# A change to a kernel

A Trainium2 kernel in raw Bass. Each change is traced through the code before it is run; then its result is given, and at the end why.

## The inputs

The reference program's inputs, by name, type and shape:

~~~text
x: float32 [2, 128, 256]
ctx_1024: float32 [2, 2048, 128]
mask_BxS2_bf1: bool [2, 2048]
L0_xattn_Wq: float32 [256, 2048]
L0_xattn_Wk: float32 [128, 1024]
L0_xattn_Wv: float32 [128, 1024]
L0_xattn_Wo: float32 [2048, 256]
L0_attn_W_in: float32 [256, 512]
L0_attn_conv_w: float32 [256, 256, 4]
L0_attn_conv_b: float32 [256]
L0_attn_W_x: float32 [256, 160]
L0_attn_W_dt: float32 [128, 256]
L0_attn_b_dt: float32 [256]
L0_attn_A_log: float32 [256, 16]
L0_attn_D: float32 [256]
L0_attn_W_out: float32 [256, 256]
L0_ffn_w1: float32 [1024, 256]
L0_ffn_w2: float32 [256, 1024]
L1_xattn_Wq: float32 [256, 256]
L1_xattn_bq: float32 [256]
L1_xattn_Wk: float32 [128, 256]
L1_xattn_bk: float32 [256]
L1_xattn_Wv: float32 [128, 256]
L1_xattn_bv: float32 [256]
L1_xattn_Wkv_dca: float32 [128, 512]
L1_xattn_bkv_dca: float32 [512]
L1_xattn_qn_w: float32 [16]
L1_xattn_qn_b: float32 [16]
L1_xattn_kn_w: float32 [16]
L1_xattn_kn_b: float32 [16]
L1_xattn_kn_dca_w: float32 [16]
L1_xattn_kn_dca_b: float32 [16]
L1_xattn_Wo: float32 [256, 256]
L1_xattn_bo: float32 [256]
L1_attn_qkv: float32 [256, 768]
L1_attn_o_proj: float32 [256, 256]
L1_attn_gamma: float32 [256]
L1_attn_beta: float32 [256]
L1_ffn_gate_W_packed: int32 [2048, 128]
L1_ffn_gate_scales: float32 [2048, 8]
L1_ffn_up_W_packed: int32 [2048, 128]
L1_ffn_up_scales: float32 [2048, 8]
L1_ffn_down_W_packed: int32 [256, 1024]
L1_ffn_down_scales: float32 [256, 64]
L2_xattn_Wq: float32 [256, 2048]
L2_xattn_Wk: float32 [128, 1024]
L2_xattn_Wv: float32 [128, 1024]
L2_xattn_Wo: float32 [2048, 256]
L2_attn_q_w: float32 [256, 256]
L2_attn_q_b: float32 [256]
L2_attn_k_w: float32 [256, 256]
L2_attn_k_b: float32 [256]
L2_attn_v_w: float32 [256, 256]
L2_attn_v_b: float32 [256]
L2_attn_o_w: float32 [256, 256]
L2_attn_o_b: float32 [256]
L2_attn_q_norm_gamma: float32 [16]
L2_attn_q_norm_beta: float32 [16]
L2_attn_k_norm_gamma: float32 [16]
L2_attn_k_norm_beta: float32 [16]
L2_ffn_norm_w: float32 [256]
L2_ffn_router_w: float32 [32, 256]
L2_ffn_w1: float32 [32, 256, 256]
L2_ffn_w2: float32 [32, 128, 256]
L2_ffn_sg: float32 [256, 256]
L2_ffn_su: float32 [256, 256]
L2_ffn_sd: float32 [256, 256]
L3_xattn_Wq: float32 [256, 2048]
L3_xattn_Wk: float32 [128, 1024]
L3_xattn_Wv: float32 [128, 1024]
L3_xattn_Wo: float32 [2048, 256]
L3_attn_in_proj_w: float32 [1288, 256]
L3_attn_out_proj_w: float32 [256, 512]
L3_attn_D: float32 [8]
L3_attn_dt_bias: float32 [8]
L3_attn_A_log: float32 [8]
L3_attn_bnorm_w: float32 [128]
L3_attn_cnorm_w: float32 [128]
L3_attn_ln_w: float32 [256]
L3_attn_ln_b: float32 [256]
L3_ffn_gate_w: float32 [8, 256]
L3_ffn_w13: float32 [8, 512, 256]
L3_ffn_w2: float32 [8, 256, 256]
L3_ffn_sw1: float32 [256, 256]
L3_ffn_sw2: float32 [256, 256]
L3_ffn_sw3: float32 [256, 256]
L3_ffn_expert_bias: float32 [8]
~~~

## The kernel

This version passes the check below. Parts that the changes do not touch are left out, as marked.

~~~python
from collections import namedtuple
from contextlib import ExitStack
import numpy as np
import concourse.bass as bass
from concourse import mybir
from concourse.alu_op_type import AluOpType as ALU
ACT = mybir.ActivationFunctionType
AX_X = mybir.AxisListType.X
F32 = mybir.dt.float32
BF16 = mybir.dt.bfloat16
F16 = mybir.dt.float16
I32 = mybir.dt.int32
U8 = mybir.dt.uint8
P = 128
B = 2
D = 256
DC = D // P
T = B * P
CTX = 2048
CD = 128
KT = CTX // P
# ... lines 22 to 27 left out
def semaphores(nc, stack, prefix, names, numbers=None):
    names = names.split()
    assert numbers is None or len(names) <= len(numbers), (prefix, len(names))
# ... lines 31 to 42 left out
def begin(nc, stack, dram):
# ... lines 44 to 65 left out
    k.ctx = sb("ctx", [P, 2, B * KT, CD], F16)
    k.ctxT = sb("ctxT", [P, 2, B, CTX], F16)
    k.arena = [sb(f"arena{i}", [P, ARENA]) for i in range(2)]
    k.ps = stack.enter_context(nc.psum_tensor("ps", [P, 8, 512], F32))
    k.psh = k.ps[:].rearrange("p a n -> p (a n)").bitcast(F16).rearrange("p (a n) -> p a n", a=8)
    k.psi = k.ps[:].rearrange("p a n -> p (a n)").bitcast(I32).rearrange("p (a n) -> p a n", a=8)
    k.g = semaphores(nc, stack, "g", "x_loaded first_w0 first_w1 mask_loaded keys_loaded0 keys_loaded1 values_loaded0 values_loaded1 "
                               "keys_high0 keys_high1 keys_low0 keys_low1 values_high0 values_high1 values_low const_id const_zero const_ones const_copied "
                               "var_ready std_ready xn_ready xnT_psum xnT_ready dve_chain act_chain pool_chain "
# ... lines 75 to 79 left out
    k.dve_n = k.act_n = k.pool_n = 0
# ... lines 81 to 85 left out
        last = k.nc.vector.bn_stats(k.stats[:, b, :], x[:, b, :])
    chain(last)
    for b in range(B):
        last = k.nc.vector.bn_aggr(k.mv[:, b, :], k.stats[:, b, :])
    chain(last)
def ln_vector(k, dve, x, out, eps, n):
    nc, g = k.nc, k.g
    chain = Chain(dve, g.dve_chain, k.dve_n)
# ... lines 94 to 98 left out
        last = nc.vector.tensor_scalar(out[:, b, :], x[:, b, :], k.mv[:, b, 0:1], k.rstd[:, 0, b:b + 1],
                                       ALU.subtract, ALU.mult)
    last.then_inc(g.xn_ready, 1)
    k.dve_n = chain.n
# ... lines 103 to 105 left out
def ln_twice_vector(k, dve, x, once, twice, eps, n):
    nc, g = k.nc, k.g
    chain = Chain(dve, g.dve_chain, k.dve_n)
# ... lines 109 to 122 left out
    k.dve_n = chain.n
# ... lines 124 to 126 left out
def keep_busy(k, bank, count, data=None):
    for _ in range(count):
        k.nc.tensor.matmul(k.ps[:, bank, :], k.identh[:], k.ctxT[:, 0, 0, 0:512] if data is None else data,
                           start=True, stop=True)
def xT_tensor(k, pe, src, bank, n, cols=None):
    pe.wait_ge(k.g.xn_ready, n + 1)
    for c in range(DC):
        for b in range(B):
            part = src[:, b, c * P:(c + 1) * P] if cols is None else src[:, b, c:D:DC]
            last = k.nc.tensor.transpose(k.ps[:, bank, c * T + b * P:c * T + (b + 1) * P], part, k.ident[:])
    last.then_inc(k.g.xnT_psum, 1)
def xT_scalar(k, act, dst, bank):
    act.wait_ge(k.g.xnT_psum, k.xt + 1)
    k.nc.scalar.copy(dst.rearrange("p c t -> p (c t)"), k.ps[:, bank, :]).then_inc(k.g.xnT_ready, 1)
def load(k, sp, slot, names):
    sem = (k.g.w_loaded0, k.g.w_loaded1)[slot]
    at = 0
# ... lines 144 to 168 left out
    at, out = 0, []
# ... lines 170 to 179 left out
XH, XG, HD = 16, 8, 128
GW = 2 * DC * HD + HD + HD + 2 * D
# ... lines 182 to 184 left out
XPUP = 16384.0
ASC = 16.0
DEEP = 5
BODY = 4
UNITS = 2 * BODY
PRIMED = 3
LASTI = XH // BODY - 1
def iterations(eng, body):
    body(0, True, False)
    with eng.Fori(1, LASTI) as i:
        body(i, False, False)
    body(LASTI, False, True)
def unit(i, u, final):
    return (i, u) if u < UNITS else None if final else (i + 1, u - UNITS)
def xattn_layer(k, name, slot, loaded, stage_loads):
    nc, g = k.nc, k.g
    n = k.ln
    ps = k.ps
    wdram = k.dram[f"{name}_w"]
    opening = name == "L0_xattn"
    experts = {"L2_xattn": 0, "L3_xattn": 4}.get(name)
    if experts == 0:
        k.coded0 = k.stack.enter_context(nc.sbuf_tensor("coded0", [P, WE], BF16))
    with ExitStack() as stack:
        def sb(nm, shape, dt=F32):
            return stack.enter_context(nc.sbuf_tensor(f"{name}_{nm}", shape, dt))
        s = semaphores(nc, stack, name, "wq0 wq1 wv0 wv1 out_done qT_psum qT_ready qk_psum qk_high qk_ready s_ready "
                 "s_read0 s_read1 p_ready r_raw r_ready p_high p_low t_hi0 t_hi1 t_lo0 t_lo1 mixed_hi mixed_lo "
                 "oT_ready oh_psum oh_ready mask_ready last_psum last_hi last_lo0 last_lo1", k.turns[slot])
# ... lines 214 to 220 left out
        pt = k.arena[slot][:, 2 * GW:2 * GW + 2 * CTX].bitcast(F16)\
            .rearrange("p (s a t q) -> p s a t q", s=2, t=KT, a=2)
# ... lines 223 to 230 left out
        if experts is not None:
            weigh = Weigh(sb("round", [P, WE]), sb("exp", [P, FE // 2, WE // BLK]), sb("inv", [P, FE // 2, WE // BLK]))
        oT = sb("oT", [P, T])
        oh = sb("oh", [P, T])
        wq = [w[:, i, 0:2 * DC * HD].rearrange("p (h c d) -> p h c d", h=2, c=DC) for i in range(2)]
        wkT = [w[:, i, 512:640] for i in range(2)]
        wv = [w[:, i, 640:768] for i in range(2)]
        wo = [w[:, i, 768:768 + 2 * D].rearrange("p (h d) -> p h d", h=2) for i in range(2)]
# ... lines 239 to 243 left out
        O = [ps[:, 4 + h, 0:T] for h in range(2)]
        TAIL = [ps[:, 4 + h, T:2 * T] for h in range(2)]
        TURNED = [k.psh[:, at, :].rearrange("p (t q) -> p t q", q=P) for at in range(4)]
        PREP = ps[:, 6, :]
        OUT = ps[:, 7, :]
        def rows_of(part, b):
            return k.ctx[:, part, b * KT:(b + 1) * KT, :].rearrange("p t f -> p (t f)")
        def head_before(i, u, first):
            return None if u % 2 or (first and u == 0) else (i, u // 2 - 1) if u else (i - 1, BODY - 1)
        def projected(i, u, final):
            return None if final or u not in (2, 6) else (i + 1, u // 4)
        def split(i, u, final):
            return None if final or u not in (3, 7) else (i + 1, u // 4)
        with nc.Block() as block:
            @block.sync
            def _(sp):
# ... lines 260 to 265 left out
                def turn_high(i, u, early):
                    sp.wait_ge(s.p_high, 2 * (UNITS * i + u) + 2)
                    if not early:
                        sp.wait_ge(s.mixed_hi, UNITS * i + u - 1)
                    sp.dma_start_transpose(pt[:, u % 2, 0, :, :], pp[:, u % 2, 0, :]).then_inc(t_hi[u % 2], 16)
                def turn_low(i, u, early):
                    sp.wait_ge(s.p_low, 2 * (UNITS * i + u) + 2)
                    if not early:
                        sp.wait_ge(s.mixed_lo, UNITS * i + u - 1)
                    sp.dma_start_transpose(pt[:, u % 2, 1, :, :], pp[:, u % 2, 1, :]).then_inc(t_lo[u % 2], 16)
                if not opening:
                    stage_loads(sp)
                def body(i, first, final):
                    for u in range(UNITS):
                        early = first and u < 2
                        if u == 0 and not final:
                            sp.wait_ge(s.qk_psum, 2 * i + 1)
                            load_q(i + 1, 0)
                        if u == 4 and not final:
                            sp.wait_ge(s.qk_psum, 2 * i + 2)
                            load_q(i + 1, 1)
                        if u == 3 and not first:
                            sp.wait_ge(s.out_done, BODY * i)
                            load_v(i, 1)
                        if u == 7 and not final:
                            sp.wait_ge(s.out_done, BODY * i + 2)
                            load_v(i + 1, 0)
                        if not (final and u == UNITS - 1):
                            turn_high(i, u, early)
                            turn_low(i, u, early)
                        if experts == 0 and u == 5 and i < 2:
                            load_experts(k, sp, 2 + i, 2 + i)
                for i in range(XH // BODY):
                    body(i, i == 0, i == LASTI)
# ... lines 300 to 305 left out
            def _(pe):
                nc.tensor.matmul(OUT, k.ident[:], k.zeros[:], start=True, stop=True, skip_group_check=True)
# ... lines 308 to 312 left out
                def q_project(i, j, first):
# ... lines 314 to 321 left out
                    for h in range(2):
                        for c in range(DC):
                            last = nc.tensor.matmul(PREP[:, h * T:(h + 1) * T], wq[j][:, h, c, :], k.xnT[:, c, :],
                                                    start=(c == 0), stop=(c == DC - 1))
                    last.then_inc(s.qT_psum, 1)
                def qk_project(i, j):
                    pe.wait_ge(s.qT_ready, 2 * i + j + 1)
                    nc.tensor.matmul(PREP, wkT[j], qT[:].rearrange("p h t -> p (h t)"),
                                     start=True, stop=True).then_inc(s.qk_psum, 1)
                def scores(i, u, first, fresh=False):
                    h, b = u // 2, u % 2
                    pe.wait_ge(s.qk_ready, 2 * i + h // 2 + 1)
                    for at in range(4):
                        if at % 2 == 0 and not first:
                            pe.wait_ge(s_read[at // 2], UNITS * i + u)
                        if at % 2 == 0 and opening and fresh:
                            pe.wait_ge((g.keys_low0, g.keys_low1)[u], at // 2 + 1)
                        for a, (qp, cp) in enumerate(PARTS):
                            last = nc.tensor.matmul(ps[:, at, :], qk[:, h // 2, qp, h % 2, b * P:(b + 1) * P],
                                                    k.ctxT[:, cp, b, at * 512:(at + 1) * 512],
# ... lines 342 to 344 left out
                def mix_high(i, u, first):
                    h, b = u // 2 % 2, u % 2
                    pe.wait_ge(t_hi[b], 16 * (BODY * i + u // 2) + 16)
                    if opening and first and u < 2:
                        pe.wait_ge(g.values_low, u + 1)
                    for kt in range(KT):
                        for cp in range(2):
                            last = nc.tensor.matmul(O[h][:, b * P:(b + 1) * P], k.ctx[:, cp, b * KT + kt, :],
                                                    pt[:, b, 0, kt, :], start=(kt == 0 and cp == 0), stop=False,
                                                    skip_group_check=True)
                    last.then_inc(s.mixed_hi, 1)
                def mix_low(i, u):
                    h, b = u // 2 % 2, u % 2
                    pe.wait_ge(t_lo[b], 16 * (BODY * i + u // 2) + 16)
                    for kt in range(KT):
                        last = nc.tensor.matmul(O[h][:, b * P:(b + 1) * P], k.ctx[:, 0, b * KT + kt, :],
                                                pt[:, b, 1, kt, :], start=False, stop=(kt == KT - 1),
                                                skip_group_check=True)
                    last.then_inc(s.mixed_lo, 1)
                def turn_last(part):
                    done = (s.p_high, s.p_low)[part]
                    for half in range(2):
                        pe.wait_ge(done, 2 * XH * B - 1 + half)
                        for t in range(KT // 2):
                            at = (half * KT // 2 + t) * P
                            last = nc.tensor.transpose(TURNED[2 * part + half][:, t, :],
                                                       pp[:, 1, part, at:at + P], k.identh[:])
                        last.then_inc(s.last_psum, 1)
                def mix_last(part):
                    for half in range(2):
                        if part:
                            pe.wait_ge((s.last_lo0, s.last_lo1)[half], 1)
                        else:
                            pe.wait_ge(s.last_hi, half + 1)
                        for kt in range(half * KT // 2, (half + 1) * KT // 2):
                            for cp in range(2 - part):
                                last = nc.tensor.matmul(O[1][:, P:2 * P], k.ctx[:, cp, KT + kt, :], pt[:, 1, part, kt, :],
                                                        start=(kt == 0 and cp == 0 and part == 0),
                                                        stop=(kt == KT - 1 and part == 1), skip_group_check=True)
                    last.then_inc((s.mixed_hi, s.mixed_lo)[part], 1)
                def tail_values(i, h, first):
                    if h % 2 == 0 and not first:
                        pe.wait_ge(wv_sem[h // 2], 16 * i)
                    pe.wait_ge(s.oT_ready, BODY * i + h + 1)
                    nc.tensor.matmul(TAIL[h % 2], wv[h // 2], oT[:], start=True, stop=True).then_inc(s.oh_psum, 1)
                def tail_out(i, h):
                    pe.wait_ge(s.oh_ready, BODY * i + h + 1)
                    for b in range(B):
                        last = nc.tensor.matmul(OUT[:, b * D:(b + 1) * D], oh[:, b * P:(b + 1) * P],
# ... lines 394 to 406 stand in the diff
                        if group:
                            q_project(*group, False)
                        if ahead:
                            scores(*ahead, False)
# ... lines 411 to 417 stand in the diff
                q_project(0, 0, True)
                keep_busy(k, 1, 2, still)
                qk_project(0, 0)
                keep_busy(k, 1, 7, still)
                scores(0, 0, True, True)
                scores(0, 1, False, True)
                q_project(0, 1, True)
# ... lines 425 to 435 stand in the diff
                xT_scalar(k, act, k.xnT, 0)
                nc.scalar.activation(unused[:], k.zero[:], ACT.Exp, bias=k.zero[:])
                def q_copy(i, j):
                    act.wait_ge(s.qT_psum, 2 * i + j + 1)
                    nc.scalar.copy(qT[:].rearrange("p h t -> p (h t)"), PREP).then_inc(s.qT_ready, 1)
                def qk_high(i, j):
                    act.wait_ge(s.qk_psum, 2 * i + j + 1)
                    nc.scalar.mul(qk[:, j, 0, :, :].rearrange("p h t -> p (h t)"), PREP, QUP)\
                        .then_inc(s.qk_high, 1)
                def probs(i, u):
                    act.wait_ge(s.s_read1, UNITS * i + u + 1)
                    nc.scalar.activation(sm[:, u % 2, :], sm[:, u % 2, :], ACT.Exp, bias=mx[:, u % 2, 1:2],
                                         scale=-1.0, accum_out=rs[:, u % 2:u % 2 + 1]).then_inc(s.p_ready, 1)
                def weight(i, u):
                    act.wait_ge(s.r_raw, UNITS * i + u + 1)
                    nc.scalar.mul(rr[:, u % 2:u % 2 + 1], raw[:, u % 2:u % 2 + 1], anyone[:, u % 2:u % 2 + 1])\
                        .then_inc(s.r_ready, 1)
                def p_high(i, u, half, early):
                    at = slice(half * CTX // 2, (half + 1) * CTX // 2)
                    if half == 0:
                        act.wait_ge(s.r_ready, UNITS * i + u + 1)
                        if not early:
                            act.wait_ge(t_hi[u % 2], 16 * (BODY * i + u // 2))
                    nc.scalar.mul(pp[:, u % 2, 0, at], sm[:, u % 2, at], rr[:, u % 2:u % 2 + 1]).then_inc(s.p_high, 1)
                def mixed_copy(i, h):
                    act.wait_ge(s.mixed_lo, UNITS * i + 2 * h + 2)
                    nc.scalar.mul(oT[:], O[h % 2], 1.0 / XPUP).then_inc(s.oT_ready, 1)
                def values_copy(i, h, early):
                    act.wait_ge(s.oh_psum, BODY * i + h + 1)
# ... lines 465 to 470 stand in the diff
                        group, parts = projected(i, u, final), split(i, u, final)
                        if ahead:
                            probs(*ahead)
                        if head:
                            mixed_copy(*head)
                        if parts:
                            qk_high(*parts)
                        if ahead:
                            weight(*ahead)
                            p_high(*ahead, 0, False)
# ... lines 481 to 493 stand in the diff
                    act.wait_ge(g.keys_loaded1, 16)
                    for half in range(2):
                        at = slice(half * CTX // 2, (half + 1) * CTX // 2)
                        nc.scalar.copy(k.ctxT[:, 0, 1, at], raw_context(k, 1)[0][:, at]).then_inc(g.keys_high1, 1)
                    act.wait_ge(g.values_loaded0, 16)
                    nc.scalar.copy(rows_of(0, 0), raw_context(k, 0)[1]).then_inc(g.values_high0, 1)
                for u in range(2):
                    probs(0, u)
                    if u:
                        qk_high(0, 1)
                    else:
                        act.wait_ge(s.mask_ready, 3)
                    weight(0, u)
                    p_high(0, u, 0, True)
                    p_high(0, u, 1, True)
# ... lines 509 to 519 stand in the diff
                    constants_pool(k, pool)
                    for half in range(2):
                        at = slice(half * CTX // 2, (half + 1) * CTX // 2)
                        pool.wait_ge(g.keys_high1, half + 1)
                        nc.gpsimd.tensor_tensor(k.ctxT[:, 1, 1, at], raw_context(k, 1)[0][:, at], k.ctxT[:, 0, 1, at],
                                                ALU.subtract).then_inc(g.keys_low1, 1)
                    pool.wait_ge(g.values_high0, 1)
                    nc.gpsimd.tensor_tensor(rows_of(1, 0), raw_context(k, 0)[1], rows_of(0, 0), ALU.subtract)\
# ... lines 528 to 533 left out
                if experts is not None:
                    experts_pool(k, pool, weigh, experts)
            @block.vector
            def _(dve):
# ... lines 538 to 545 left out
                def any_key():
                    nc.vector.tensor_reduce(anyone[:], mask32, AX_X, ALU.max).then_inc(s.mask_ready, 1)
                    dve.wait_ge(s.mask_ready, 2)
                    nc.vector.tensor_scalar(anyone[:], anyone[:], 0.0, XPUP, ALU.is_gt, ALU.mult).then_inc(s.mask_ready, 1)
                def q_low(i, j):
                    dve.wait_ge(s.qk_high, 2 * i + j + 1)
                    nc.vector.scalar_tensor_tensor(qk[:, j, 1, :, :].rearrange("p h t -> p (h t)"), PREP, QUP,
                                                   qk[:, j, 0, :, :].rearrange("p h t -> p (h t)"),
                                                   ALU.mult, ALU.subtract).then_inc(s.qk_ready, 1)
                def maxima(i, u, half, early):
                    b = u % 2
                    dve.wait_ge(s.s_ready, 2 * (UNITS * i + u) + half + 1)
                    if half == 0 and not early:
                        dve.wait_ge(s.p_low, 2 * (UNITS * i + u - 1))
                    if half:
                        dve.wait_ge(s.s_read0, UNITS * i + u + 1)
# ... lines 562 to 568 left out
                def invert(i, u):
                    dve.wait_ge(s.p_ready, UNITS * i + u + 1)
                    nc.vector.reciprocal(raw[:, u % 2:u % 2 + 1], rs[:, u % 2:u % 2 + 1]).then_inc(s.r_raw, 1)
                def p_low(i, u, half, early):
                    at = slice(half * CTX // 2, (half + 1) * CTX // 2)
                    dve.wait_ge(s.p_high, 2 * (UNITS * i + u) + half + 1)
                    if half == 0 and not early:
                        dve.wait_ge(t_lo[u % 2], 16 * (BODY * i + u // 2))
                    nc.vector.scalar_tensor_tensor(pp[:, u % 2, 1, at], sm[:, u % 2, at], rr[:, u % 2:u % 2 + 1],
                                                   pp[:, u % 2, 0, at], ALU.mult, ALU.subtract).then_inc(s.p_low, 1)
                def body(i, first, final):
                    for u in range(UNITS):
                        ahead, after, parts = unit(i, u + 2, final), unit(i, u + 3, final), split(i, u, final)
                        if ahead:
                            invert(*ahead)
                        if after:
                            maxima(*after, 0, False)
                            maxima(*after, 1, False)
                        if ahead:
                            p_low(*ahead, 0, False)
# ... lines 589 to 598 stand in the diff
                    nc.vector.tensor_tensor(k.ctxT[:, 1, 0, at], raw_context(k, 0)[0][:, at], k.ctxT[:, 0, 0, at],
                                            ALU.subtract).then_inc(g.keys_low0, 1)
                if opening:
                    dve.wait_ge(g.keys_loaded0, 16)
                    for half in range(2):
                        at = slice(half * CTX // 2, (half + 1) * CTX // 2)
                        nc.vector.tensor_copy(k.ctxT[:, 0, 0, at], raw_context(k, 0)[0][:, at]).then_inc(g.keys_high0, 1)
# ... lines 606 to 622 left out
                p_low(0, 1, 0, True)
                p_low(0, 1, 1, True)
                if experts is None:
                    iterations(dve, body)
                else:
                    for i in range(LASTI + 1):
                        body(i, i == 0, i == LASTI)
# ... lines 630 to 639 stand in the diff
MN, MK, MR = 16, 4, 128
A_LOG_CAP = 80.0
LOG1P_SWITCH = 2.0 ** -9
def mamba_layer(k, name, slot, loaded, stage_loads):
    nc, g, ps, n = k.nc, k.g, k.ps, k.ln
    NHALF = MN // 2
    COPIES = 3 * 2 * MN
# ... lines 647 to 650 left out
    with ExitStack() as stack:
# ... lines 652 to 677 left out
        with nc.Block() as block:
# ... lines 679 to 693 left out
            def _(pe):
# ... lines 695 to 758 left out
                for b in range(B):
                    nc.tensor.matmul(ps[:, 4 + b, 0:D], z[:, 0, b * P:(b + 1) * P], w_out[:, 0, :],
                                     start=True, stop=False, skip_group_check=True)
                    for c in range(DC):
                        nc.tensor.matmul(ps[:, 4 + b, c * P:(c + 1) * P], xs[:, c, b * P:(b + 1) * P], k.ident[:],
                                         start=False, stop=False, skip_group_check=True)
                pe.wait_ge(s.gated, 2)
                for b in range(B):
                    nc.tensor.matmul(ps[:, 4 + b, 0:D], z[:, 1, b * P:(b + 1) * P], w_out[:, 1, :],
                                     start=False, stop=True, skip_group_check=True).then_inc(s.out_psum, 1)
            @block.scalar
            def _(act):
# ... lines 771 to 778 left out
                for c in range(DC):
                    last = nc.scalar.copy(xcp[:, c, :, MK - 1:],
# ... lines 781 to 793 left out
                nc.scalar.copy(dr, ps[:, 3, 0:T]).then_inc(s.dr_ready, 1)
# ... lines 795 to 813 left out
            def _(dve):
                ln_vector(k, dve, k.x, k.xn, LN_EPS, n)
                chain = Chain(dve, g.dve_chain, k.dve_n)
# ... lines 817 to 890 left out
                k.dve_n = chain.n
# ... lines 892 to 904 left out
def bit_layer(k, name, slot, loaded, stage_loads):
    nc, g, ps, n = k.nc, k.g, k.ps, k.ln
# ... lines 907 to 909 left out
    with ExitStack() as stack:
# ... lines 911 to 928 left out
        with nc.Block() as block:
# ... lines 930 to 969 left out
            def _(act):
# ... lines 971 to 982 left out
                nc.scalar.copy(flat(xqT[:]), psb[:, 1, 0:DC * T]).then_inc(s.xqT_ready, 1)
# ... lines 984 to 992 left out
                for b in range(B):
                    act.wait_ge(s.hqT_psum, b + 1)
                    for half in range(2):
                        at = slice(half * FC // 2, (half + 1) * FC // 2)
                        nc.scalar.copy(hqT[:, at, b * P:(b + 1) * P], c3(psb[:, 6 + b, 0:FH], FC)[:, at, :])\
                            .then_inc(s.hqT_ready, 1)
            @block.vector
            def _(dve):
# ... lines 1001 to 1003 left out
                chain = Chain(dve, g.dve_chain, k.dve_n)
# ... lines 1005 to 1030 left out
                k.dve_n = chain.n
    k.ln += 1
CS = 1.0 / 16.0
def causal_layer(k, name, slot, loaded, stage_loads):
    nc, g, ps, n = k.nc, k.g, k.ps, k.ln
    qkv, wo, gamma, beta = pieces(k, slot, (DC * 3 * D, DC * D, DC, DC))
    qkv, wo = c3(qkv, DC), c3(wo, DC)
    with ExitStack() as stack:
# ... lines 1039 to 1048 left out
        oT = sb("oT", [P, DC, T])
# ... lines 1050 to 1052 left out
        with nc.Block() as block:
# ... lines 1054 to 1057 left out
            def _(pe):
# ... lines 1059 to 1081 left out
                for b in range(B):
                    tok = slice(b * P, (b + 1) * P)
# ... lines 1084 to 1102 left out
                for b in range(B):
                    for c in range(DC):
                        last = nc.tensor.matmul(ps[:, 7, b * D:(b + 1) * D], oT[:, c, b * P:(b + 1) * P], wo[:, c, :],
# ... lines 1106 to 1108 left out
            def _(act):
# ... lines 1110 to 1117 left out
                nc.scalar.copy(flat(qkT[:, 1, :, :]), ps[:, 2, :]).then_inc(s.q_ready, 1)
                act.wait_ge(s.v_psum, 1)
                nc.scalar.copy(flat(v[:]), ps[:, 3, :]).then_inc(s.v_ready, 1)
# ... lines 1121 to 1126 left out
                nc.scalar.copy(flat(pT[:]), ps[:, 5, 0:T]).then_inc(s.pT_ready, 1)
                act.wait_ge(s.o_psum, 1)
                nc.scalar.copy(flat(oT[:]), ps[:, 6, :]).then_inc(s.o_ready, 1)
            @block.vector
            def _(dve):
                ln_twice_vector(k, dve, k.x, k.xn, y, LN_EPS, n)
                chain = Chain(dve, g.dve_chain, k.dve_n)
# ... lines 1134 to 1149 left out
                k.dve_n = chain.n
# ... lines 1151 to 1156 left out
def fp4_layer(k, name, slot, loaded, stage_loads):
    nc, g, ps, n = k.nc, k.g, k.ps, k.ln
# ... lines 1159 to 1165 left out
    with ExitStack() as stack:
# ... lines 1167 to 1175 left out
        with nc.Block() as block:
# ... lines 1177 to 1204 left out
            def _(act):
                ln_scalar(k, act, n)
                def spread(i):
                    act.wait_ge(s.a_ready, i + 1)
                    at, width = parts[i]
                    nc.scalar.mul(ints[:, at:at + width], ints[:, at:at + width], 4097.0).then_inc(s.z_ready, 1)
# ... lines 1211 to 1222 left out
            def _(dve):
# ... lines 1224 to 1231 left out
                chain = Chain(dve, g.dve_chain, k.dve_n)
# ... lines 1233 to 1270 left out
                k.dve_n = chain.n
# ... lines 1272 to 1280 left out
def heads_layer(k, name, slot, loaded, stage_loads):
    nc, g, ps, n = k.nc, k.g, k.ps, k.ln
    wq, wk, wv, wo, cols, bq, bk, bv, bo = pieces(k, slot, (DC * D,) * 4 + (4,) + (D,) * 4)
    wq, wk, wv, wo = (c3(w, DC) for w in (wq, wk, wv, wo))
    GROUPS = B * NH // 4
    with ExitStack() as stack:
        def sb(nm, shape, dt=F32):
            return stack.enter_context(nc.sbuf_tensor(f"{name}_{nm}", shape, dt))
        s = semaphores(nc, stack, name, "q_psum v_psum v_ready h_ready sub_ready sq_ready var_ready std_ready qk_ready qkT_psum qT_ready "
                 "km_ready s_psum p_cent p_exp pT_psum pT_ready o_psum o_ready oT_psum oT_ready out_psum", k.turns[slot])
# ... lines 1291 to 1302 left out
        oT = sb("oT", [P, DC, T])
        with nc.Block() as block:
# ... lines 1305 to 1308 left out
            def _(pe):
# ... lines 1310 to 1320 left out
                for b in range(B):
                    for c in range(DC):
                        last = nc.tensor.matmul(ps[:, 3, b * D:(b + 1) * D], k.xnT[:, c, b * P:(b + 1) * P],
                                                wv[:, c, :], start=(c == 0), stop=(c == DC - 1))
# ... lines 1325 to 1375 left out
                pe.wait_ge(s.oT_ready, 1)
                for b in range(B):
                    for c in range(DC):
                        last = nc.tensor.matmul(ps[:, 5, b * D:(b + 1) * D], oT[:, c, b * P:(b + 1) * P], wo[:, c, :],
# ... lines 1380 to 1382 left out
            def _(act):
# ... lines 1384 to 1405 left out
                for u in range(GROUPS):
# ... lines 1407 to 1412 left out
                    nc.scalar.copy(flat(pT[:, u % 2, :, :]), ps[:, 1 + u % 2, :]).then_inc(s.pT_ready, 1)
# ... lines 1414 to 1421 left out
                nc.scalar.copy(flat(oT[:]), ps[:, 4, :]).then_inc(s.oT_ready, 1)
            @block.vector
            def _(dve):
                ln_vector(k, dve, k.x, k.xn, LN_EPS, n)
                chain = Chain(dve, g.dve_chain, k.dve_n)
# ... lines 1427 to 1482 left out
                k.dve_n = chain.n
# ... lines 1484 to 1490 left out
def moe_layer(k, name, slot, loaded, stage_loads):
    nc, g, ps, n = k.nc, k.g, k.ps, k.ln
# ... lines 1493 to 1495 left out
    with ExitStack() as stack:
# ... lines 1497 to 1522 left out
        def w13(e, part):
            return parts[:, e % DEEP, part, 0:UP].rearrange("p (c n) -> p c n", c=DC)
# ... lines 1525 to 1528 left out
        with nc.Block() as block:
# ... lines 1530 to 1585 left out
            def _(act):
                def w_high(e):
# ... lines 1588 to 1590 left out
                    nc.scalar.mul(parts[:, e % DEEP, 0, :], ring[:, e % RING, :], QUP).then_inc(s.w_high, 1)
                def w2_scale(e):
                    if e >= 2:
                        act.wait_ge(s.w2_low, e - 1)
                    nc.scalar.mul(w2s[:, e % 2, :], ring[:, e % RING, UP:], QUP).then_inc(s.w2_scaled, 1)
# ... lines 1596 to 1601 left out
                def act_high(e):
# ... lines 1603 to 1605 left out
                    nc.scalar.copy(ap[:, e % 3, 0, :], av[:, e % 3, :]).then_inc(s.a_high, 1)
# ... lines 1607 to 1615 left out
                nc.scalar.copy(flat(hT[:]), ps[:, 0, :]).then_inc(s.hT_ready, 1)
                nc.scalar.copy(flat(hTp[:, 0, :, :]), ps[:, 0, :]).then_inc(s.hT_high, 1)
# ... lines 1618 to 1641 left out
            def _(dve):
                ln_vector(k, dve, k.x, k.xn, LN_EPS, n)
                chain = Chain(dve, g.dve_chain, k.dve_n)
# ... lines 1645 to 1731 left out
                k.dve_n = chain.n
# ... lines 1733 to 1736 left out
QTP_AT = KNT_AT - 12 * T
V_AT = 4616
def fine_xattn_layer(k, name, slot, loaded, stage_loads):
    nc, g, ps, n = k.nc, k.g, k.ps, k.ln
    pieces_ = pieces(k, slot, (DC * D, 2 * D, 2 * D, DC * D, 4 * D, 6, D, 2 * D, 2 * D, D))
    wq, wkv, wdca, wo, wod, cols, bq, bkv, bdca, bo = pieces_
    wq, wo, wod = c3(wq, DC), c3(wo, DC), c3(wod, 4)
    v = k.arena[slot][:, V_AT:V_AT + B * KT * D].bitcast(F16)\
        .rearrange("p (t h s d) -> p t h s d", t=B * KT, h=NH, s=2)
    scr = k.arena[slot][:, V_AT + B * KT * D:]
    GROUPS = B * KT // FGR
    UN = NH * B
    wkv_h, bkv_h = (w.rearrange("p (h e) -> p h e", h=NH) for w in (wkv, bkv))
    with ExitStack() as stack:
        def sb(nm, shape, dt=F32):
            return stack.enter_context(nc.sbuf_tensor(f"{name}_{nm}", shape, dt))
        s = semaphores(nc, stack, name, "wc_ready b_high b_masked b_ready w_high w_low k_low v_low p_high p_low "
# ... lines 1754 to 1757 left out
                 "s_ready s_read0 s_read1 m_ready p_ready r_raw r_ready t_hi0 t_hi1 t_lo0 t_lo1 mixed_hi mixed_lo "
                 "oT_ready out_psum", k.turns[slot])
# ... lines 1760 to 1763 left out
        oT = other[:, QTP_AT + 8 * T:QTP_AT + 12 * T].rearrange("p (c t) -> p c t", c=4)
        sm = sb("sm", [P, 2, CTX])
        pp = sb("pp", [P, 2, 2, CTX], F16)
        pt = sb("pt", [P, 2, 2, KT, P], F16)
# ... lines 1768 to 1777 left out
        smf, ptf = sm[:].rearrange("p a n -> p (a n)"), pt[:].rearrange("p s a t q -> p (s a t q)").bitcast(F32)
# ... lines 1779 to 1806 left out
        O = [ps[:, 4 + c % 2, c // 2 * T:(c // 2 + 1) * T] for c in range(4)]
        KEYS = [ps[:, 4 + i, :].rearrange("p (c t) -> p c t", c=DC) for i in range(2)]
        OUT = ps[:, 7, :]
        with nc.Block() as block:
            @block.sync
            def _(sp):
                stage_loads(sp)
                for u in range(UN):
                    sp.wait_ge(s.p_high, 2 * u + 2)
                    if u >= 2:
                        sp.wait_ge(s.mixed_hi, u - 1)
                    sp.dma_start_transpose(pt[:, u % 2, 0, :, :], pp[:, u % 2, 0, :]).then_inc(t_hi[u % 2], 16)
                    sp.wait_ge(s.p_low, 2 * u + 2)
                    if u >= 2:
                        sp.wait_ge(s.mixed_lo, u - 1)
                    sp.dma_start_transpose(pt[:, u % 2, 1, :, :], pp[:, u % 2, 1, :]).then_inc(t_lo[u % 2], 16)
            @block.gpsimd
            def _(pool):
# ... lines 1825 to 1836 left out
                for gi in range(GROUPS):
# ... lines 1838 to 1840 left out
                    at = slice(tile % KT * P, (tile % KT + FGR) * P)
                    nc.gpsimd.tensor_tensor(knT[:, 1, :, tile // KT, at], knf[:, gi % 2, :, :],
                                            knT[:, 0, :, tile // KT, at], ALU.subtract).then_inc(s.k_low, 1)
# ... lines 1844 to 1850 left out
            def _(pe):
                wait_weights(k, pe, slot, loaded)
                def products(gi):
                    if gi >= 2:
                        pe.wait_ge(s.kn_ready, gi - 1)
                    for t in range(FGR):
                        tile = FGR * gi + t
                        for a, (cp, wpart) in enumerate(PARTS):
                            nc.tensor.matmul(ps[:, 2 * (gi % 2) + t, :],
                                             k.ctxT[:, cp, tile // KT, tile % KT * P:(tile % KT + 1) * P],
# ... lines 1861 to 1888 left out
                for gi in range(GROUPS):
# ... lines 1890 to 1908 left out
                    if gi == 7:
                        pe.wait_ge(s.w_low, 2)
                        pe.wait_ge(s.qT_ready, 2)
                        for b in range(B):
                            for a, (cp, wpart) in enumerate(PARTS):
# ... lines 1914 to 1943 left out
                def mix(u, part):
                    h, b = u // 2, u % 2
                    pe.wait_ge((t_hi, t_lo)[part][b], 16 * (u // 2) + 16)
# ... lines 1947 to 1952 left out
                    last.then_inc((s.mixed_hi, s.mixed_lo)[part], 1)
                def out(c):
                    pe.wait_ge(s.oT_ready, c + 1)
# ... lines 1956 to 2003 left out
            def _(act):
# ... lines 2005 to 2067 left out
                def chunk(c):
                    act.wait_ge(s.mixed_lo, 8 * c + 8)
                    nc.scalar.mul(oT[:, c, :], O[c], 1.0 / XPUP).then_inc(s.oT_ready, 1)
# ... lines 2071 to 2075 left out
                nc.scalar.copy(pdT.rearrange("p b c q -> p (b c q)"), ps[:, 6, :]).then_inc(s.dpT_ready, 1)
                probs(1)
                p_high(1)
                for u in range(UN):
# ... lines 2080 to 2082 left out
                    if u == 1:
                        act.wait_ge(s.do_psum, 1)
                        nc.scalar.copy(flat(odT), ps[:, 6, :]).then_inc(s.do_ready, 1)
# ... lines 2086 to 2089 left out
            def _(dve):
# ... lines 2091 to 2228 left out
                def invert(u):
                    mine = slice(u % 2, u % 2 + 1)
                    dve.wait_ge(s.p_ready, u + 1)
                    nc.vector.tensor_scalar(raw[:, mine], rs[:, mine], 1.0 / XPUP, None, ALU.mult).then_inc(s.r_raw, 1)
# ... lines 2233 to 2283 left out
def ssd_layer(k, name, slot, loaded, stage_loads):
    nc, g, ps, n = k.nc, k.g, k.ps, k.ln
# ... lines 2286 to 2289 left out
    with ExitStack() as stack:
# ... lines 2291 to 2320 left out
        with nc.Block() as block:
# ... lines 2322 to 2398 left out
            def _(act):
# ... lines 2400 to 2410 left out
                for b in range(B):
                    act.wait_ge(s.x_psum, b + 1)
                    nc.scalar.copy(xv[:, b, :], ps[:, 3 + b, :]).then_inc(s.x_ready, 1)
# ... lines 2414 to 2512 left out
FE, FTOP = 8, 2
BLK = 32
NB = D // BLK
WE = 6 * D
SPARE, RAW_MIDDLE, RAW_LAST, TURNED = 10752, 4096, 4608, 2048
# ... lines 2518 to 2534 left out
    at = SPARE + (e - 1 if e < 4 else e - 4) * WE // 2
# ... lines 2536 to 2541 left out
def expert_exponents(k, dve, w, e):
    nc, g = k.nc, k.g
    dve.wait_ge(g.raw_loaded, 16 * e + 16)
    ex = w.exp[:, e % 4, :]
    nc.vector.tensor_reduce(ex, raw_expert(k, e).rearrange("p (n k) -> p n k", k=BLK), AX_X, ALU.max,
                            apply_absolute_value=True).then_inc(g.w_exp, 1)
    dve.wait_ge(g.w_exp, 2 * e + 1)
    nc.vector.tensor_scalar(ex.bitcast(I32), ex.bitcast(I32), EXPONENT, None, ALU.bitwise_and).then_inc(g.w_exp, 1)
def expert_rounds(k, dve, w, e):
    dve.wait_ge(k.g.w_scaled, 2 * e + 2)
    if e:
        dve.wait_ge(k.g.w_coded, 2 * e)
    k.nc.vector.tensor_scalar(w.round[:].bitcast(I32), raw_expert(k, e).bitcast(I32), EXPONENT, None, ALU.bitwise_and)\
        .then_inc(k.g.w_bits, 1)
# ... lines 2556 to 2558 left out
    half = WE // 2
# ... lines 2560 to 2594 left out
def fp8_layer(k, name, slot, loaded, stage_loads):
    nc, g, ps, n = k.nc, k.g, k.ps, k.ln
# ... lines 2597 to 2599 left out
    with ExitStack() as stack:
# ... lines 2601 to 2637 left out
        with nc.Block() as block:
# ... lines 2639 to 2642 left out
            def _(pe):
# ... lines 2644 to 2694 left out
                pe.wait_ge(g.w_turned, 16 * FE)
# ... lines 2696 to 2728 left out
            def _(act):
# ... lines 2730 to 2743 left out
                def copy_piece(i):
                    act.wait_ge(s.pieces, i + 1)
                    nc.scalar.copy(piece_to(i), piece_bank(i)).then_inc(s.pieces_act, 1)
# ... lines 2747 to 2756 left out
                nc.scalar.copy(flat(hT[:]), ps[:, 7, :]).then_inc(s.shT_ready, 1)
# ... lines 2758 to 2876 left out
def setup_block(k):
    nc, g = k.nc, k.g
    w = k.dram["L0_xattn_w"]
    with nc.Block() as block:
        @block.sync
        def _(sp):
# ... lines 2883 to 2890 left out
            sp.dma_start(raw_context(k, 0)[1], k.dram["ctx"][:, 0:CTX]).then_inc(g.values_loaded0, 16)
            head_weights(1, g.first_w1)
            sp.dma_start(raw_context(k, 1)[1], k.dram["ctx"][:, CTX:2 * CTX]).then_inc(g.values_loaded1, 16)
# ... lines 2894 to 2951 left out
        for at, (build, name, _) in enumerate(plan):
# ... lines 2953 to 2963 left out
def lay_xattn(a, pre):
    wq = a[pre + "Wq"].reshape(DC, P, XG, 2, HD).transpose(2, 1, 3, 0, 4).reshape(XG, P, -1)
    wk = a[pre + "Wk"].reshape(CD, XG, HD).transpose(1, 2, 0)
    wv = a[pre + "Wv"].reshape(CD, XG, HD).transpose(1, 0, 2)
    wo = a[pre + "Wo"].reshape(XG, 2, HD, D).transpose(0, 2, 1, 3).reshape(XG, P, -1)
# ... lines 2969 to 2996 left out
    both = [np.concatenate([rows(w1[e]), w2[e]], axis=1) for e in range(ME)]
# ... lines 2998 to 3033 left out
~~~

## The check

Each version is built for the chip and then run in the instruction-level simulator with its race detector on. The run must end, and the outputs must be finite and agree with the reference within bounds. A version can fail by a data race, a semaphore race, a deadlock, NaN or inf, wrong values, a read of memory that it has not written, or a refusal by the build. The simulator fills memory that was never written with NaN and refuses most reads of bytes that still belong to an earlier tile. The race detector takes semaphore waits and drains, with what follows from them, as order. Queue order serves between TensorE's matmuls and transposes, except in the row-tile case below; on another engine it does not order a compute instruction's write after an earlier compute instruction's read, whatever the distance. It also counts as data races, when nothing orders them, two engines on one PSUM bank and 32-partition quadrant, reads included; two matmuls from different row tiles of one tiling mode into one bank and quadrant; and two Pool instructions in which different Q7 cores both read or both write the same 16 partitions, the cores being counted from each operand's start partition. A wait on an engine's compute instruction covers its earlier compute instructions. Most reads of SBUF or PSUM bytes last written under another tensor's name are refused, padding included.

## Change 1, to the kernel above

~~~diff
--- before.py
+++ after.py
@@ -394,13 +394,24 @@
                                                 wo[h // 2][:, h % 2, :], start=False, stop=True,
                                                 skip_group_check=True)
                     last.then_inc(s.out_done, 1)
+                def values_last(b):
+                    pe.wait_ge(s.oT_ready, XH + b)
+                    at = slice(b * P, (b + 1) * P)
+                    nc.tensor.matmul(TAIL[1][:, at], wv[1], oT[:, at], start=True, stop=True).then_inc(s.oh_psum, 1)
+                def out_last(b):
+                    pe.wait_ge(s.oh_ready, XH + b)
+                    nc.tensor.matmul(OUT[:, b * D:(b + 1) * D], oh[:, b * P:(b + 1) * P], wo[1][:, 1, :], start=False,
+                                     stop=True, skip_group_check=True).then_inc(s.out_done, 1)
                 def body(i, first, final):
                     for u in range(UNITS):
                         ahead, group, head = unit(i, u + 3, final), projected(i, u, final), head_before(i, u, first)
                         mixed = head_before(i, u - 1, first)
                         if final and u == UNITS - 1:
+                            mix_last(0)
                             tail_out(*mixed)
                             break
+                        if final and u == UNITS - 2:
+                            turn_last(0)
                         mix_high(i, u, first)
                         if mixed:
                             tail_out(*mixed)
@@ -411,7 +422,7 @@
                         if head:
                             tail_values(*head, first)
                         if final and u == UNITS - 2:
-                            turn_last(0)
+                            turn_last(1)
                         mix_low(i, u)
                         if group:
                             qk_project(*group)
@@ -425,11 +436,11 @@
                 scores(0, 2, False)
                 qk_project(0, 1)
                 iterations(pe, body)
-                turn_last(1)
-                mix_last(0)
+                values_last(0)
                 mix_last(1)
-                tail_values(LASTI, BODY - 1, False)
-                tail_out(LASTI, BODY - 1)
+                out_last(0)
+                values_last(1)
+                out_last(1)
             @block.scalar
             def _(act):
                 ln_scalar(k, act, n)
@@ -465,6 +476,20 @@
                     if not early:
                         act.wait_ge(s.out_done, BODY * i + h)
                     nc.scalar.copy(oh[:], TAIL[h % 2]).then_inc(s.oh_ready, 1)
+                def last_copy(part, half):
+                    act.wait_ge(s.last_psum, 2 * part + half + 1)
+                    act.wait_ge((s.mixed_hi, s.mixed_lo)[part], XH * B - 2)
+                    nc.scalar.copy(pt[:, 1, part, half * KT // 2:(half + 1) * KT // 2, :], TURNED[2 * part + half])\
+                        .then_inc((s.last_hi, s.last_lo1)[part], 1)
+                def mixed_last(b):
+                    at = slice(b * P, (b + 1) * P)
+                    act.wait_ge(s.mixed_lo, XH * B - 1 + b)
+                    nc.scalar.mul(oT[:, at], O[1][:, at], 1.0 / XPUP).then_inc(s.oT_ready, 1)
+                def values_copy_last(b):
+                    at = slice(b * P, (b + 1) * P)
+                    act.wait_ge(s.oh_psum, XH + b)
+                    act.wait_ge(s.out_done, XH - 1)
+                    nc.scalar.copy(oh[:, at], TAIL[1][:, at]).then_inc(s.oh_ready, 1)
                 def body(i, first, final):
                     for u in range(UNITS):
                         ahead, head = unit(i, u + 2, final), head_before(i, u, first)
@@ -481,13 +506,11 @@
                             p_high(*ahead, 1, False)
                         if group:
                             q_copy(*group)
+                        if final and u == UNITS - 2:
+                            last_copy(0, 0)
+                            last_copy(0, 1)
                         if head:
                             values_copy(*head, first and u == 2)
-                def last_copy(part, half):
-                    act.wait_ge(s.last_psum, 2 * part + half + 1)
-                    act.wait_ge((s.mixed_hi, s.mixed_lo)[part], XH * B - 2)
-                    nc.scalar.copy(pt[:, 1, part, half * KT // 2:(half + 1) * KT // 2, :], TURNED[2 * part + half])\
-                        .then_inc((s.last_hi, s.last_lo1)[part], 1)
                 q_copy(0, 0)
                 qk_high(0, 0)
                 if opening:
@@ -509,11 +532,11 @@
                     if u == 0:
                         q_copy(0, 1)
                 iterations(act, body)
-                last_copy(0, 0)
-                last_copy(0, 1)
                 last_copy(1, 1)
-                mixed_copy(LASTI, BODY - 1)
-                values_copy(LASTI, BODY - 1, False)
+                mixed_last(0)
+                values_copy_last(0)
+                mixed_last(1)
+                values_copy_last(1)
             @block.gpsimd
             def _(pool):
                 if opening:
@@ -589,10 +612,11 @@
                             p_low(*ahead, 1, False)
                         if parts:
                             q_low(*parts)
-                        if experts is not None and u == 0:
-                            expert_exponents(k, dve, weigh, experts + i)
-                        if experts is not None and u == 3:
-                            expert_rounds(k, dve, weigh, experts + i)
+                        at = UNITS * i + u
+                        if experts is not None and at % 6 == 0 and at // 6 < FE // 2:
+                            expert_exponents(k, dve, weigh, experts + at // 6)
+                        if experts is not None and at % 6 == 3 and at // 6 < FE // 2:
+                            expert_rounds(k, dve, weigh, experts + at // 6)
                 def keys_low(half):
                     at = slice(half * CTX // 2, (half + 1) * CTX // 2)
                     dve.wait_ge(g.keys_high0, half + 1)
@@ -630,10 +654,11 @@
                 dve.wait_ge(s.last_psum, 3)
                 dve.wait_ge(s.mixed_lo, XH * B - 2)
                 nc.vector.tensor_copy(pt[:, 1, 1, 0:KT // 2, :], TURNED[2]).then_inc(s.last_lo0, 1)
-                dve.wait_ge(s.out_done, XH)
-                k.dve_n += 1
-                nc.vector.tensor_tensor(k.x[:].rearrange("p b d -> p (b d)"), OUT,
-                                        k.x[:].rearrange("p b d -> p (b d)"), ALU.add).then_inc(g.dve_chain, 1)
+                for b in range(B):
+                    dve.wait_ge(s.out_done, XH + b)
+                    k.dve_n += 1
+                    nc.vector.tensor_tensor(k.x[:, b, :], OUT[:, b * D:(b + 1) * D], k.x[:, b, :], ALU.add)\
+                        .then_inc(g.dve_chain, 1)
                 dve.wait_ge(g.dve_chain, k.dve_n)
     k.ln += 1
     k.xt += 1
~~~

### Trace

1. The diff, hunk by hunk.
 - PE: adds `values_last(b)` (TAIL[1] half, reads `oT`, increments `oh_psum`) and `out_last(b)` (OUT half, reads `oh`, increments `out_done`). `mix_last(0)` goes into the final u=7, `turn_last(0)` ahead of `mix_high` at u=6, `turn_last(1)` ahead of `mix_low` at u=6.
 - PE tail: `values_last(0)`, `mix_last(1)`, `out_last(0)`, `values_last(1)`, `out_last(1)`.
 - ACT: `last_copy` is defined earlier; adds `mixed_last(b)` (reads O[1] half, writes `oT` half) and `values_copy_last(b)` (reads TAIL[1] half, writes `oh` half). `last_copy(0, *)` moves into the final u=6.
 - ACT tail: `last_copy(1,1)`, then the four half steps.
 - DVE: expert steps go to `at % 6` positions.
 - DVE tail: the final add is split by b, waiting on `out_done` XH+b.

2. Counts for the last iteration, i=3. Units 24 to 31 belong to it, and unit 31 is the one turned by PE. `turn_last(0)` waits `p_high` 63 and 64, produced by ACT at u=5 (`ahead` is unit 7). Can PE at u=6 block that? `p_high(3,7)` waits `t_hi[1]` at 16·15=240, from unit 29's turn, which waits `mixed_hi` 28, reached at PE u=3. `maxima` for unit 31 needs scores issued at PE u=4. `turn_last(1)` waits `p_low` 63 and 64, which DVE issues at u=5 after `t_lo[1]` 240 and `mixed_lo` 28. None depends on PE u=6, so no cycle here.

3. Are banks 0 to 3 free for the transposes? The exp of unit 31 waits `s_read1` 32, and the second half of `maxima` waits `s_read0` 32 before it. `p_high` 63 follows from the exp, so both score halves have been read. `turn_last(0)` writes banks 0,1 and `turn_last(1)` banks 2,3. `last_psum` reaches 1,2 and then 3,4, matching `2 * part + half + 1` and DVE's wait for 3.

4. ACT at the final u=6: `mixed_copy(3,2)` waits `mixed_lo` 30 (unit 29), then `last_copy(0,0)` and `(0,1)` wait `last_psum` 1,2 and `mixed_hi` 30, so unit 29's `pt[:, 1, 0]` has been consumed. Then `values_copy(3,2)` waits `oh_psum` 15, from PE `tail_values(3,2)`, which waits `oT_ready` 15, already given. PE at u=7 waits `last_hi` 1,2 and then `oh_ready` 15. These all resolve.

5. Tail counts. `oT_ready` is 15 after head 14, then 16 and 17 from `mixed_last`; `oh_psum`, `oh_ready` and `out_done` go 15, 16, 17 alike. Waits at XH+b are 16 and 17. `mixed_last(b)` waits `mixed_lo` 31+b: 31 from `mix_low(3,6)`, 32 from `mix_last(1)`. Arithmetic agrees.

6. Who else is in bank 5 when ACT runs `mixed_last(0)`? It reads `O[1][:, at]`, and `O[1]` is `ps[:, 5, 0:T]`. Its wait, `mixed_lo` 31, is met by PE's last matmul of `mix_low(3,6)` in u=6. PE's next item is `mix_last(0)` in u=7, 32 matmuls into `O[1][:, P:2 * P]`, same bank 5, all four quadrants. Search for an edge:
 - ACT between: `values_copy(3,2)` waits `oh_psum` 15 (u=6) and `out_done` 14 (`tail_out(3,1)`, u=5). `last_copy(1,1)` waits `last_psum` 4 (u=6) and `mixed_lo` 30. None follows `mix_last(0)`.
 - PE: before `mix_last(0)` it waits only `last_hi` 1,2, given by ACT before `mixed_last(0)`.
 `mixed_hi` 32, which marks the end of `mix_last(0)`, is waited on by nobody here. The ACT read and the PE writes are therefore unordered. Before the change `mixed_copy(LASTI, 3)` waited `mixed_lo` 32, after every bank 5 matmul. The Trainium skill's PSUM page says any pair of two engines on one bank and quadrant collides, disjoint columns included. This pair is a bank conflict.

7. `values_copy_last(0)`: it reads `TAIL[1][:, 0:128]`, bank 5 columns 256 to 383, once `oh_psum` is 16 and `out_done` 15. After `values_last(0)` PE issues `mix_last(1)`, writing bank 5 columns 128 to 255, behind `last_lo0`/`last_lo1` only. No edge joins the two: a second conflict.

8. The `has_written` bits on that path: `values_last(0)` uses `start=True` in bank 5 between `mix_last(0)` and `mix_last(1)`. The PSUM page states that such a matmul clears the bits of the whole 2 KiB bank over the quadrants written. `mix_last(1)` then begins with `start=False` (part is 1) onto columns 128 to 255 whose bits are clear, so its kt=0 product overwrites the high-part sum. Head 15 of batch 1 would keep only its low term. That is finite and wrong, seen at the comparison.

9. The split add on DVE reads `OUT[:, 0:D]`, bank 7, at `out_done` 16. PE's `out_last(1)` writes bank 7 columns 256 to 511 after `oh_ready` 17, which ACT gives without any DVE wait. Unordered again, a third conflict.

10. Expert steps: `at` 0, 6, 12, 18 give exponents 0 to 3, and 3, 9, 15, 21 the rounds, four of each as before. SP loads experts 2 and 3 at its positions 5 and 13, and position 13 needs `p_low` of unit 13, given by DVE at position 11, before DVE waits at 18. `exp` rows `e % 4` are distinct. The body of `load_experts` and the waits inside the Pool code are left out. `UNITS * i + u` with a loop register is the form already used in waits.

11. Weighing. The counts let the run proceed, so a hang is not expected. The overwritten sum of step 8 is certain but shows only at the output comparison. The bank 5 pair of step 6 has no edge on any schedule and arises in the first layer to use this function, with steps 7 and 9 behind it. The forecast is a data race through a PSUM bank conflict, with wrong values as the second expectation.

Verdict before the run: it fails with a data race (chance of passing: 2 in 100).

### Result

The version failed with a data race.

~~~text
PsumBankConflict: PSUM bank conflict (core 0): Activation READ(ps) and the earlier PE WRITE(ps) both use PSUM bank 5, partitions 0-31, and nothing orders them: the earlier instruction is PE instruction #2036 and engine Activation is only synchronized with PE instructions through #2014.
Prior Instruction I-2079 :  PE Matmult out=[dt.float32@ps_set+2688:[[4096, 128], [1, 128]]] in=[dt.float16@arena0_set+10496:[[27904, 128], [1, 128]], dt.float16@ctx_set+7424:[[8192, 128], [1, 128]]] start_tensor_calc=False stop_tensor_calc=False tile_size=(128, 128) tile_position=(0, 0) 
Current Instruction I-2477 : ACT Activation wait:S[L0_xattn_mixed_lo]>=31 out=[dt.float32@L0_xattn_oT_set:[[256, 128], [1, 128]]] in=[dt.float32@ps_set+2560:[[4096, 128], [1, 128]], 0, 0.00006103515625, 0] func=ActivationFunctionType.Identity  update:S[L0_xattn_oT_ready]++1
~~~

## Trying a fix

Step 6 found this: PE #2036 is a `mix_last(0)` matmul at bank 5 column 128; the Activation is `mixed_last(0)`, behind `mixed_lo` 31. Bank 6, idle by then, can take unit 31's sums, which also cures steps 7 and 8. Step 9 needs both adds behind `out_done` 17.

~~~diff
--- before.py
+++ after.py
@@ -379,5 +379,5 @@
                         for kt in range(half * KT // 2, (half + 1) * KT // 2):
                             for cp in range(2 - part):
-                                last = nc.tensor.matmul(O[1][:, P:2 * P], k.ctx[:, cp, KT + kt, :], pt[:, 1, part, kt, :],
+                                last = nc.tensor.matmul(PREP[:, P:2 * P], k.ctx[:, cp, KT + kt, :], pt[:, 1, part, kt, :],
                                                         start=(kt == 0 and cp == 0 and part == 0),
                                                         stop=(kt == KT - 1 and part == 1), skip_group_check=True)
@@ -485,5 +485,5 @@
                     at = slice(b * P, (b + 1) * P)
                     act.wait_ge(s.mixed_lo, XH * B - 1 + b)
-                    nc.scalar.mul(oT[:, at], O[1][:, at], 1.0 / XPUP).then_inc(s.oT_ready, 1)
+                    nc.scalar.mul(oT[:, at], (O[1], PREP)[b][:, at], 1.0 / XPUP).then_inc(s.oT_ready, 1)
                 def values_copy_last(b):
                     at = slice(b * P, (b + 1) * P)
@@ -656,5 +656,5 @@
                 nc.vector.tensor_copy(pt[:, 1, 1, 0:KT // 2, :], TURNED[2]).then_inc(s.last_lo0, 1)
                 for b in range(B):
-                    dve.wait_ge(s.out_done, XH + b)
+                    dve.wait_ge(s.out_done, XH + 1)
                     k.dve_n += 1
                     nc.vector.tensor_tensor(k.x[:, b, :], OUT[:, b * D:(b + 1) * D], k.x[:, b, :], ALU.add)\
~~~

`mix_last` now writes only bank 6, whose last readers precede `qk_ready` 8, while ACT reads bank 5. The start flag of `values_last(0)` clears bits in bank 5 alone, so unit 31's high sum survives. DVE reads bank 7 after the last matmul there. No count changes. The remaining risk is a left-out use of bank 6, or a fault in the moved expert steps that the first message hid; both look less likely than a pass. Chance of passing: 85 in 100.

The patched version passed the check.

The pass confirms the patch as a whole; it was not run on a chip. It cures the bank 5 pair: `mix_last` and ACT's early reads now use different banks. No hunk was tested alone. Step 9 does not strictly "need" both adds behind `out_done` 17, since an edge from the first add to `out_last(1)` would also serve. The chosen wait gives up that add's overlap with the second half; the other half steps keep theirs.

## Why change 1 failed

The check's description gives the rule, and the Trainium skill's PSUM page agrees: two engines may not use one bank and quadrant unordered, even at disjoint columns. Before the change, `mixed_copy(LASTI, BODY - 1)` read `O[1]` behind every matmul into it, `tail_values(LASTI, BODY - 1)` wrote bank 5 only after the `oT_ready` of that copy, and the single add waited for all of `OUT`.

A chip is exposed too: by that page, accesses that overlap in time end with status 1004 and mostly wrong reads (not run). Whatever the timing, its `has_written` rule lets `values_last(0)` spoil the open sum.

The trace in hindsight. The forecast was right, and step 6 decided it. Its aside that the old `mixed_lo` 32 came after every bank 5 matmul is too wide, since `tail_values(LASTI, BODY - 1)` wrote bank 5 later, ordered by `oT_ready`; the finding does not rest on it. The message settles only step 6. Steps 7, 8 and 9 hold by the code, but no run showed them separately. The patched version has none of these faults: `mix_last` leaves bank 5, and both adds wait for `out_done` 17. Step 10 noted that the body of `load_experts` and the waits inside the Pool code are left out; the verdict did not rest on them.

To carry over. When a final read or add is split into halves to start earlier, check which later matmuls of the other half still use the same PSUM bank, and whether any `start=True` now falls between two parts of an open sum there.
